# A change to a kernel

A Trainium2 kernel in raw Bass. Each change is traced through the code before it is run; then its result is given, and at the end why.

## The inputs

From the reference program:

~~~python
kernel_name = 'mk_vit_tower_postln_d1_tok_img512_r4_fbab72'
~~~

The reference program's inputs, by name, type and shape:

~~~text
x: float32 [64, 84, 84, 3]
L0_tok_conv_w: float32 [16, 16, 15, 128]
L0_tok_conv_b: float32 [128]
L0_tok_gamma: float32 [128]
L0_tok_beta: float32 [128]
L0_tok_dense_w: float32 [128, 128]
L0_tok_dense_b: float32 [128]
L0_attn_K1_w: float32 [128, 128]
L0_attn_K1_b: float32 [128]
L0_attn_Q1_w: float32 [128, 128]
L0_attn_K2_w: float32 [128, 128]
L0_attn_K2_b: float32 [128]
L0_attn_Q2_w: float32 [128, 128]
L0_attn_V_w: float32 [128, 128]
L0_attn_lambda_q1: float32 [8, 1]
L0_attn_lambda_k1: float32 [8, 1]
L0_attn_lambda_q2: float32 [8, 1]
L0_attn_lambda_k2: float32 [8, 1]
L0_attn_gn_w: float32 [128]
L0_attn_gn_b: float32 [128]
L0_attn_out_w: float32 [128, 128]
L0_attn_out_b: float32 [128]
L0_ffn_gfc1_w: float32 [128, 128]
L0_ffn_gfc1_b: float32 [128]
L0_ffn_gfc2_w: float32 [8, 128]
L0_ffn_gfc2_b: float32 [8]
L0_ffn_W1: float32 [512, 128]
L0_ffn_b1: float32 [512]
L0_ffn_W2: float32 [128, 512]
L0_ffn_b2: float32 [128]
L0_ffn_ln_g: float32 [128]
L0_ffn_ln_b: float32 [128]
L0_ffn_tv_W1: float32 [8, 512, 128]
L0_ffn_tv_b1: float32 [8, 512]
L0_ffn_tv_W2: float32 [8, 128, 512]
L0_ffn_tv_b2: float32 [8, 128]
L0_ffn_tv_ln_g: float32 [8, 128]
L0_ffn_tv_ln_b: float32 [8, 128]
~~~

## The kernel

This version passes the check below. Parts that the changes do not touch are left out, as marked.

~~~python
import concourse.bass as bass
from concourse import mybir
from contextlib import ExitStack
P = 128
NI, NS = 64, 25
NTOK = NI * NS
D, H, HD = 128, 8, 16
F, NE = 512, 8
KT = 8
NP = KT // 2
NSH = 5
TM = 128
ST = 2 * TM
NSTEP = -(-NTOK // ST)
NTILE = -(-NTOK // TM)
NQ = 4
QI, QT = NI // NQ, NTOK // NQ
NG = NI // 4
NC = F // P
PAD = 8
TP = NTOK + PAD
NPS = NG // 2
LAG = 3
NU8 = NG // 2
UI = NI // NU8
# ... lines 26 to 31 stand in the diff
TERMS = [(0, 0), (0, 1), (0, 2), (1, 0), (1, 1), (2, 0)]
RE = NE * NJ
RB = len(TERMS) * RE
R = RB + 3 * NJ
WROW = NC * SJ * P
# ... lines 37 to 39 left out
NR = 4
NK = SJ // NR
KR = (NE + 1) * NJ
G0 = RB - RE
WSLOT = NK * P
# ... lines 45 to 56 left out
def step_tokens(s):
    n = min(ST, NTOK - s * ST)
    return n, min(n, TM), -(-n // TM)
def build(nc, cst_d, wconv_d, xcol_d, tvw_d, sce_d, scb_d, out_d):
# ... lines 61 to 64 left out
    AX = mybir.AxisListType
    ctx = ExitStack()
    with ctx:
        def sb(name, cols, rows=P, dt=f32):
            return ctx.enter_context(nc.sbuf_tensor(name, [rows, cols], dt))
        def sem(name):
            return ctx.enter_context(nc.semaphore(name))
        cst = sb("cst", NCONST)
        arena = sb("arena", 2 * NI * P)
        hid = sb("hid", NC * TP)
        wrow = sb("wrow", NC * WSLOT)
        rowc = sb("rowc", 3 + NJ)
# ... lines 77 to 83 stand in the diff
        PS = ctx.enter_context(nc.psum_tensor("PS", [P, 8, 512], f32))
        def C(name, rows=P):
            a, b = COL[name]
            return cst[0:rows, a:b]
# ... lines 88 to 99 left out
        vtok = take(NG * D).rearrange("p (g c) -> p g c", g=NG)
        E = take(ES * UC).rearrange("p (u c) -> p u c", u=ES)
        prob = take(2 * 4 * H * 32).rearrange("p (n g h k) -> p n g h k", n=2, g=4, h=H)
        kE = hid[:, 0:2 * 2 * H * UI * NS].rearrange("p (s b h i k) -> p s b h i k", s=2, b=2, h=H, i=UI)
# ... lines 104 to 118 stand in the diff
        wr = sb("wr", ES * UX)
        lamw = sb("lamw", UX)
        lprod = sb("lprod", 2 * H)
        lexp = sb("lexp", 2 * H)
# ... lines 123 to 138 stand in the diff
        cst_loaded = sem("cst_loaded")
        wrow_loaded = [sem(f"wrow_loaded{i}") for i in range(NC)]
# ... lines 141 to 143 left out
        weff_ready = sem("weff_ready")
# ... lines 145 to 161 stand in the diff
        probs_zeroed = sem("probs_zeroed")
# ... lines 163 to 166 left out
        v_done = sem("v_done")
        v_ready = [sem("v_ready_act"), sem("v_ready_dve")]
        lprod_ready = sem("lprod_ready")
# ... lines 170 to 176 stand in the diff
        exp_done = sem("exp_done")
# ... lines 178 to 185 left out
        o_ready = sem("o_ready")
        gsum_done = sem("gsum_done")
        gmean_done = sem("gmean_done")
        gcent_done = sem("gcent_done")
# ... lines 190 to 200 stand in the diff
        gfc2_done = sem("gfc2_done")
# ... lines 202 to 220 left out
        aff_part = sem("aff_part")
# ... lines 222 to 237 stand in the diff
            return 2 * (i - i % 2) + i % 2 + (4 * LAG + 2 if L == 3 else 0)
        def merge_bank(n):
            return 4 * (n % 2) if n < NQ else 0
        def evac_merged(eng, n, h):
            cc, q = n // NQ, n % NQ
            b = merge_bank(n) + 2 * h
            dst = wflat[cc % 2].rearrange("p (r x) -> p r x", r=NR)[:, 2 * h:2 * h + 2, 512 * q:512 * q + 512]
# ... lines 245 to 254 left out
        def _(sp):
# ... lines 256 to 275 left out
            def load_rows(m, c):
                cols = slice(c * WSLOT, (c + 1) * WSLOT)
                for r in range(NR):
                    tv = tvw_d[2 * m + r % 2].rearrange("(x y) n -> x y n", y=2 * NC)[:, 2 * c + r // 2, 0:HE]
                    sp.dma_start(wrow[32 * r:32 * r + RE, cols], tv).then_inc(wrow_loaded[c], 16)
                    for j in range(NJ):
                        p0 = (j * NC + c) * NK + NR * r
                        base = tvw_d[2 * m:2 * m + 2, p0:p0 + NR, HE:HS].rearrange("h y n -> y h n")
                        dst = wrow[32 * r + RE + j:32 * r + RE + j + 1, cols].rearrange("p (y h n) -> p y h n", y=NR, h=2)
                        sp.dma_start(dst, base).then_inc(wrow_loaded[c], 16)
            def spread_keys(u):
# ... lines 287 to 291 left out
                else:
                    sp.wait_ge(scores_done, u - 1)
# ... lines 294 to 303 stand in the diff
            out_v = out_d.rearrange("(g i q) d -> i q g d", i=4, q=NS)
            for s in range(0, NPS, 2):
                sp.wait_ge(norm_done[3], 2 * (s + 2))
                for i in range(4):
                    src = t5[32 * i:32 * i + NS, s * ST:(s + 2) * ST].rearrange("p (g d) -> p g d", d=D)
                    sp.dma_start(out_v[i][:, 2 * s:2 * s + 4, :], src).then_inc(stored, 16)
            sp.wait_ge(stored, 16 * 4 * (NPS // 2))
        @block.gpsimd
        def _(pool):
            pool.memset(epsc[:, 0:1], 1e-3).then_inc(eps_set, 1)
# ... lines 314 to 321 stand in the diff
                    pool.tensor_tensor(kb[:, 2 * w + m:2 * w + m + 1], C(name), C(mask), ALU.mult).then_inc(kb_ready, 1)
# ... lines 323 to 329 stand in the diff
            pool.wait_ge(eps_set, 3)
# ... lines 331 to 336 left out
            for u in range(NU8):
# ... lines 338 to 345 left out
                pool.tensor_tensor(ev, ev, wr[:, c].unsqueeze(2).to_broadcast([P, UX, NS]), ALU.mult).then_inc(scaled, 1)
                pool.wait_ge(scaled, u + 1)
                if n >= 2:
                    pool.wait_ge(probT_done, n - 1)
# ... lines 350 to 357 stand in the diff
                               lnaff[:, D:2 * D].unsqueeze(1).to_broadcast([P, NG, D]), ALU.add).then_inc(x2b_ready, 1)
            pool.wait_ge(x2b_ready, 1)
            for s in range(NPS):
                pool.wait_ge(norm_done[2], 2 * (s + 1))
                c = slice(s * ST, (s + 1) * ST)
                v = t4[:, c].rearrange("p (t d) -> p t d", d=D)
                pool.tensor_tensor(v, v, lnaff[:, 0:D].unsqueeze(1).to_broadcast([P, 2, D]), ALU.mult).then_inc(aff_part, 1)
                pool.wait_ge(aff_part, s + 1)
# ... lines 366 to 386 stand in the diff
                    z_evac(s - 2)
            def h_evac(c):
                act.wait_ge(dense_done, c + 1)
                act.activation(t2[:, c * QT:(c + 1) * QT], PS[:, c, 0:QT], ACT.Identity, bias=C("dense_b")).then_inc(h_ready, 1)
# ... lines 391 to 397 left out
            for c in range(NQ):
                act.wait_ge(proj_done[0], c + 1)
                act.activation(qT[0][:, c * QT:(c + 1) * QT], PS[:, 4, 0:QT], ACT.Copy).then_inc(proj_ready[0], 1)
                act.wait_ge(proj_done[3], c + 1)
                src = PS[:, 7, 0:QT].rearrange("p (u k) -> p u k", u=2)
# ... lines 403 to 408 stand in the diff
                act.wait_ge(v_done, v + 1)
                act.activation(vtok[:, 4 * v:4 * v + 4, :], PS[:, 4 + v, :].rearrange("p (g c) -> p g c", g=4), ACT.Copy).then_inc(v_ready[0], 1)
            def o_part(k):
                h = k % 2
                act.wait_ge(pv_done, k + 1)
                if k >= 2:
# ... lines 415 to 468 stand in the diff
                    act.wait_ge(htrans_done, i - NQ + 1)
                act.activation(t1[:, (i % NQ) * 512:(i % NQ + 1) * 512].rearrange("p (g j s) -> p g j s", j=NJ, s=SJ),
                               PS[:, 4 + i % 2, :].rearrange("p (g s j) -> p g j s", j=NJ, s=SJ), ACT.Copy).then_inc(htok_ready, 1)
# ... lines 472 to 490 left out
            def last_rstd(j):
# ... lines 492 to 498 left out
                act.activation(rsl[:, slot(j)], sdl[:, slot(j)], ACT.Exp, scale=-0.5).then_inc(last_rstd_done, 1)
            def last_norm(L, s, dst):
                act.wait_ge(shift_done, s + 1 if L == 2 else s + LAG + 1)
                for t in range(2):
# ... lines 503 to 510 stand in the diff
                    last_norm(3, j - 1 - LAG, t5)
                if j < NPS:
                    last_norm(2, j, t4)
            last_norm(3, NPS - 1, t5)
        @block.vector
        def _(dve):
            for i in range(KT // 2):
                k = slice(2 * i, 2 * i + 2)
# ... lines 519 to 557 stand in the diff
                dve.wait_ge(proj_done[1], c + 1)
                src = PS[:, 5, 0:QT].rearrange("p (u k) -> p u k", u=2)
                for m, mask in enumerate(("even", "odd")):
                    dve.tensor_scalar(kX[:, 2 * c:2 * c + 2, 0, m, :], src, C(mask), kb[:, m:m + 1],
# ... lines 562 to 588 left out
            def prob_transpose(n):
                dve.wait_ge(prob_done, 2 * (n + 1))
                if n >= 2:
                    dve.wait_ge(pv_done, 2 * (n - 1))
                dve.transpose(probT[:, n % 2].rearrange("p g h q -> p (g h q)"),
                              prob[:, n % 2].rearrange("p g h k -> p (g h k)")).then_inc(probT_done, 1)
            oT = t1[:, 0:NTOK].rearrange("p (n g i q) -> p n i g q", n=NQ, g=4, i=4)
            def o_sum(k):
                n, h = k // 2, k % 2
                dve.wait_ge(otmp_done, k + 1)
                for i in (2 * h, 2 * h + 1):
# ... lines 600 to 626 stand in the diff
            dve.wait_ge(neglam_ready, 1)
            dve.tensor_scalar(neglam[:, H:2 * H], neglam[:, 0:H], -0.2, None, ALU.add).then_inc(neglam_ready, 1)
            soft_shift(1)
# ... lines 630 to 635 stand in the diff
                if u in (3, 5, 7):
# ... lines 637 to 672 stand in the diff
            dve.wait_ge(gate1_done, 1)
            for j in range(NJ):
                dve.tensor_scalar(gates[:, :].rearrange("p (b j) -> p j b", j=NJ)[:, j], gate1, rowc[:, 3 + j:4 + j], None,
                                  ALU.mult).then_inc(gates_ready, 1)
# ... lines 677 to 700 left out
            def residual(q):
                dve.wait_ge(ffn_done, q + 1)
                c = slice(q * 512, (q + 1) * 512)
                by_slice = [v.rearrange("p (g j s) -> p g j s", j=NJ, s=SJ) for v in (t4[:, c], t6[:, c])]
                dve.tensor_tensor(by_slice[0], PS[:, 4 + q, :].rearrange("p (g s j) -> p g j s", j=NJ, s=SJ),
                                  by_slice[1], ALU.add).then_inc(res_ready, 1)
# ... lines 707 to 718 left out
            for j in range(NPS + LAG + 1):
# ... lines 720 to 726 left out
                if LAG <= j < NPS + LAG:
                    dve.wait_ge(aff_done, j - LAG + 1)
# ... lines 729 to 741 stand in the diff
                for t in range(nt):
                    for k in range(2 * j, 2 * j + 2):
                        if s == 0 and t == 0 and k == 2 * j:
                            pe.wait_ge(weff_ready, j + 1)
                        mm = pe.matmul(PS[0:rows, s, t * TM:(t + 1) * TM], xs(s)[:, k, t * TM:t * TM + rows], weff[:, k, :],
# ... lines 747 to 752 left out
            for j in range(NP - 1):
                for s in range(NSTEP):
                    conv(s, j)
            for s in range(NSTEP):
                conv(s, NP - 1)
# ... lines 758 to 776 stand in the diff
                for w, name in enumerate(("q1", "k1", "q2", "k2")):
                    if c >= 1:
                        pe.wait_ge(proj_ready[w], (2 if w in (1, 3) else 1) * c)
                    pe.matmul(PS[:, 4 + w, 0:QT], C(name), t2[:, c * QT:(c + 1) * QT], start=True, stop=True).then_inc(proj_done[w], 1)
# ... lines 781 to 800 left out
            def values(k):
                n, h = k // 2, k % 2
                pe.wait_ge(probT_done, n + 1)
                if k >= 2:
                    pe.wait_ge(o_ready, 2 * (k - 1))
                for i in (2 * h, 2 * h + 1):
                    for g in range(4):
                        for r in range(4):
                            mm = pe.matmul(PS[32 * r:32 * r + 32, 4 + i, g * 2 * NS:(g + 1) * 2 * NS],
# ... lines 810 to 816 stand in the diff
            for u in range(2, 6):
# ... lines 818 to 820 left out
            values(0)
            scores(6)
            values(1)
# ... lines 824 to 896 stand in the diff
            mm.then_inc(gfc2_done, 1)
            keep_clock(5, 0)
# ... lines 899 to 904 stand in the diff
                    k = n if n > NQ else n - 1
                    pe.wait_ge(merged[0], k)
                    pe.wait_ge(merged[1], k)
                for k in range(4):
                    w = slice((cc % NC) * WSLOT + (4 * q + k) * P, (cc % NC) * WSLOT + (4 * q + k + 1) * P)
                    for r in range(NR):
                        mm = pe.matmul(PS[:, merge_bank(n) + r, :].rearrange("p (b k j) -> p k b j", k=4, j=NJ)[:, k], wrow[32 * r:32 * r + KR, w],
                                       gates[32 * r:32 * r + KR, :], start=True, stop=True)
                mm.then_inc(merge_done, 1)
            def hidden_transpose(i):
# ... lines 915 to 919 left out
                for g in range(4):
                    c = (i % NQ) * 512 + g * P
                    mm = pe.transpose(PS[:, 6 + i % 2, g * P:(g + 1) * P], t1[:, c:c + P], ident)
                mm.then_inc(htrans_done, 1)
            def apply1(c, q):
                i = NQ * c + q
                if i >= 2:
                    pe.wait_ge(htok_ready, i - 1)
# ... lines 928 to 934 stand in the diff
            def apply2(c, q):
                if q == 0:
                    pe.wait_ge(hid_ready, NQ * (c + 1))
                if c == 0:
                    if q < 2:
                        pe.wait_ge(htok_ready, NQ * NC - 1 + q)
# ... lines 941 to 947 stand in the diff
                          tvb[:, F:F + D].rearrange("p (j s) -> p s j", j=NJ), start=(c == 0), stop=False, skip_group_check=True)
                for b in range(QI):
                    im = q * QI + b
                    mm = pe.matmul(PS[32 * (b % 4):32 * (b % 4) + 32, 4 + q, (b // 4) * D:(b // 4 + 1) * D],
# ... lines 952 to 1008 left out
    for name, src in (("q1", "Q1"), ("k1", "K1"), ("q2", "Q2"), ("k2", "K2"), ("v", "V"), ("o", "out")):
# ... lines 1010 to 1028 left out
    for name, src in (("gamma", "tok_gamma"), ("beta", "tok_beta"), ("dense_b", "tok_dense_b"), ("k1_b", "attn_K1_b"),
                      ("k2_b", "attn_K2_b"), ("gn_w", "attn_gn_w"), ("gn_b", "attn_gn_b"), ("out_b", "attn_out_b"),
                      ("gfc1_b", "ffn_gfc1_b")):
# ... lines 1032 to 1036 left out
    put("slice", np.tile(np.eye(NJ, dtype=f4), (R // NJ, 1)))
# ... lines 1038 to 1071 left out
    cols = [KT * ST * s for s in range(NSTEP)] + [KT * NTOK]
# ... lines 1073 to 1079 left out
~~~

## The check

Each version is built for the chip and then run in the instruction-level simulator with its race detector on. The run must end, and the outputs must be finite and agree with the reference within bounds. A version can fail by a data race, a semaphore race, a deadlock, NaN or inf, wrong values, a read of memory that it has not written, or a refusal by the build. The simulator fills memory that was never written with NaN and refuses most reads of bytes that still belong to an earlier tile.

## Change 1, to the kernel above

~~~diff
--- before.py
+++ after.py
@@ -26,6 +26,7 @@
 UC = 2 * 2 * H * NS
 UX = 2 * 2 * H
 EXPS = 6
+IB = 32
 ES = 3
 NJ = 2
 SJ = P // NJ
@@ -77,7 +78,7 @@
         tvb = sb("tvb", F + D, KR)
         t1 = sb("t1", NG * P)
         t2 = sb("t2", TP)
-        t3 = sb("t3", TP)
+        t3 = sb("t3", NI * IB)
         t4 = sb("t4", NG * P)
         t5 = sb("t5", NG * P)
         t6 = sb("t6", NG * P)
@@ -104,15 +105,20 @@
         kEd = hid[:, 0:2 * 2 * H * UI * NS].rearrange("p (s b r c) -> p s b r c", s=2, b=2, r=4)
         probT = t6[:, 0:2 * 4 * H * 32].rearrange("p (n g h q) -> p n g h q", n=2, g=4, h=H)
         otmp = t5[:, NTOK:NTOK + QT].rearrange("p (i g q) -> p i g q", i=4, g=4)
-        gns = t3[:, 0:4 * NI].rearrange("p (a b) -> p a b", a=4)
         wm = [arena[:, i * NI * P:(i + 1) * NI * P].rearrange("p (x b y) -> p b x y", x=NR * NQ, b=NI) for i in range(2)]
         wflat = [arena[:, i * NI * P:(i + 1) * NI * P] for i in range(2)]
         hidv = hid[:, :].rearrange("p (c n) -> p c n", c=NC)
         b1m = t4[:, 0:NC * NI].rearrange("p (c b) -> p c b", c=NC)
-        gate1 = t4[:, 256:256 + NI]
-        ghsum = t4[:, 448:448 + NI]
+        gate1 = t4[:, TP:TP + NI]
+        ghsum = t4[:, TP + NI:TP + 2 * NI]
         gtok = t5[0:KR, 0:NI * 32].rearrange("p (b q) -> p b q", b=NI)
         gates = sb("gates", NJ * NI)
+        gns = sb("gns", 4 * NI)[:, :].rearrange("p (a b) -> p a b", a=4)
+        avg = sb("avg", P)
+        cmat = sb("cmat", P)
+        oc = sb("oc", P)
+        osum = sb("osum", 1)
+        cob = sb("cob", 1)
         mx = sb("mx", ES * UX)
         sm = sb("sm", ES * UX)
         rec = sb("rec", ES * UX)
@@ -123,16 +129,15 @@
         neglam = sb("neglam", 2 * H)
         kb = sb("kb", 4)
         epsc = sb("epsc", 2)
-        obias = sb("obias", 1)
         lnaff = sb("lnaff", 2 * D)
         mvl = sb("mvl", 8 * (NPS + LAG))
         sdl = sb("sdl", 4 * (NPS + LAG))
         rsl = sb("rsl", 4 * (NPS + LAG))
         nms = sb("nms", 4 * (NPS + LAG))
-        st = [sb(f"st{i}", NG * 6) for i in range(4)]
-        mv = [sb(f"mv{i}", NG * 2) for i in range(2)]
-        sd = [sb(f"sd{i}", NG) for i in range(2)]
-        rs = [sb(f"rs{i}", NG) for i in range(2)]
+        st = {L: sb(f"st{L}", NG * 6) for L in (0, 2, 3)}
+        mv = sb("mv", NG * 2)
+        sd = sb("sd", NG)
+        rs = sb("rs", NG)
         w_loaded = [sem(f"w_loaded{i}") for i in range(KT // 2)]
         x_loaded = [[sem(f"x_loaded{i}_{j}") for i in range(NSTEP)] for j in range(NP)]
         first_loaded = sem("first_loaded")
@@ -145,17 +150,24 @@
         conv_done = sem("conv_done")
         eps_set = sem("eps_set")
         root_warm = sem("root_warm")
-        stats_done = [sem(f"stats_done{i}") for i in range(4)]
-        aggr_done = [sem(f"aggr_done{i}") for i in range(4)]
-        sd_done = [sem(f"sd_done{i}") for i in range(2)]
-        rstd_done = [sem(f"rstd_done{i}") for i in range(2)]
-        norm_done = [sem(f"norm_done{i}") for i in range(4)]
-        trans_done = [sem(f"trans_done{i}") for i in range(3)]
+        avg_set = sem("avg_set")
+        cmat_ready = sem("cmat_ready")
+        osum_ready = sem("osum_ready")
+        oc_ready = sem("oc_ready")
+        cobias_done = sem("cobias_done")
+        cob_ready = sem("cob_ready")
+        xpads_set = sem("xpads_set")
+        hpads_set = sem("hpads_set")
+        stats_done = {L: sem(f"stats_done{L}") for L in (0, 2, 3)}
+        aggr_done = {L: sem(f"aggr_done{L}") for L in (0, 2, 3)}
+        sd_done = sem("sd_done")
+        rstd_done = sem("rstd_done")
+        norm_done = {L: sem(f"norm_done{L}") for L in (0, 2, 3)}
+        trans_done = sem("trans_done")
         z_ready = sem("z_ready")
         dense_done = sem("dense_done")
         h_ready = sem("h_ready")
         small_done = sem("small_done")
-        obias_ready = sem("obias_ready")
         lnaff_ready = sem("lnaff_ready")
         kb_ready = sem("kb_ready")
         pads_set = sem("pads_set")
@@ -170,7 +182,6 @@
         lexp_ready = sem("lexp_ready")
         neglam_ready = sem("neglam_ready")
         lamw_ready = sem("lamw_ready")
-        hb_ready = sem("hb_ready")
         scores_done = sem("scores_done")
         max_done = sem("max_done")
         shifted = sem("shifted")
@@ -190,11 +201,17 @@
         gsq_done = sem("gsq_done")
         gsqsum_done = sem("gsqsum_done")
         gvar_done = sem("gvar_done")
-        gsd_done = sem("gsd_done")
+        gln_done = sem("gln_done")
         grstd_done = sem("grstd_done")
         xn_ready = sem("xn_ready")
         attn_done = sem("attn_done")
+        rsq_ready = sem("rsq_ready")
+        rvar_done = sem("rvar_done")
+        rln_ready = sem("rln_ready")
+        rrstd_ready = sem("rrstd_ready")
         x2_ready = sem("x2_ready")
+        x2_turned = sem("x2_turned")
+        x2t_ready = sem("x2t_ready")
         gfc1_done = sem("gfc1_done")
         gh_ready = sem("gh_ready")
         ghsum_done = sem("ghsum_done")
@@ -222,16 +239,19 @@
         aff_done = sem("aff_done")
         ident = C("ident")
         steps_for = [-(-min(NTOK, QT * (c + 1)) // ST) for c in range(NQ)]
-        bank2 = [0, 1, 2, 4, 5, 6, 7, 3]
-        gbank = [bank2[2 * c] for c in range(NQ)]
-        HT, HI = NTOK // 2, NI // 2
-        gmean = [PS[:, 3, 2 * i * HI:(2 * i + 1) * HI] for i in range(2)]
-        gvar = [PS[:, 3, (2 * i + 1) * HI:(2 * i + 2) * HI] for i in range(2)]
-        def tiles(L, s):
-            if L == 0:
-                n, rows, nt = step_tokens(s)
-                return n, rows, nt, min(2 * s + nt, NTILE)
-            return ST, P, 2, 2 * s + 2
+        def ebank(q):
+            return q % 2
+        def spare(q, i):
+            return PS[:, ebank(q), QT + i * QI:QT + (i + 1) * QI]
+        def cols(q):
+            return slice(q * QT, (q + 1) * QT)
+        def by_image(t, q):
+            return t[:, q * QT:(q + 1) * QT].rearrange("p (b k) -> p b k", k=NS)
+        def x2_tokens(q):
+            return t3[:, q * QI * IB:(q + 1) * QI * IB].rearrange("p (b k) -> p b k", k=IB)[:, :, 0:NS]
+        def tiles(s):
+            n, rows, nt = step_tokens(s)
+            return n, rows, nt, min(2 * s + nt, NTILE)
         def slot(j):
             return slice(4 * j + (2 if j >= NPS else 0), 4 * j + (4 if j >= LAG else 2))
         def last_tile(L, i):
@@ -294,10 +314,11 @@
                 for r in range(4):
                     f = slice(32 * r, 32 * r + 32)
                     sp.dma_start(kEd[f, u % 2, :, r, :], kX[f, u].rearrange("p b m k -> p b (m k)")).then_inc(keys_spread[u % 2], 16)
-            for c in range(NC):
+            for c in range(NC - 1):
                 load_rows(0, c)
             for u in range(NU8):
                 spread_keys(u)
+            load_rows(0, NC - 1)
             for c in range(NC):
                 sp.wait_ge(merge_done, NQ * (c + 1))
                 load_rows(1, c)
@@ -314,8 +335,11 @@
             pool.memset(epsc[:, 1:2], 1e-5).then_inc(eps_set, 1)
             pool.memset(t2[:, NTOK:NTOK + PAD], 0.0).then_inc(pads_set, 1)
             pool.memset(lamw[:, :], 1.0).then_inc(eps_set, 1)
-            pool.memset(t3[:, NTOK:TP], 0.0).then_inc(pads_set, 1)
+            pool.memset(t3[:, :].rearrange("p (b k) -> p b k", k=IB)[:, :, NS:IB], 0.0).then_inc(xpads_set, 1)
+            pool.memset(avg[:, :], 1.0 / D).then_inc(avg_set, 1)
             pool.memset(rowc[:, :], 0.0).then_inc(rowc_zeroed, 1)
+            pool.wait_ge(first_loaded, 16)
+            pool.tensor_scalar(cmat[:, :], ident, -1.0 / D, None, ALU.add).then_inc(cmat_ready, 1)
             pool.wait_ge(cst_loaded, 16)
             for w, name in enumerate(("k1_b", "k2_b")):
                 for m, mask in enumerate(("even", "odd")):
@@ -323,7 +347,6 @@
             pool.wait_ge(conv_done, NSTEP)
             for b in range(2):
                 pool.memset(qT[b][:, NTOK:TP], 0.0).then_inc(pads_set, 1)
-            pool.memset(t4[:, NTOK:TP], 0.0).then_inc(pads_set, 1)
             for i in range(2):
                 pool.memset(kEd[:, i], 0.0).then_inc(spread_zeroed, 1)
             pool.wait_ge(neglam_ready, 2)
@@ -350,8 +373,8 @@
                 e4 = E[:, slot, :].rearrange("p (g b h k) -> p g b h k", g=2, b=2, k=NS)
                 pool.tensor_tensor(prob[:, n % 2, g:g + 2, :, 0:NS], e4[:, :, 0], e4[:, :, 1],
                                    ALU.add).then_inc(prob_done, 1)
-            pool.wait_ge(trans_done[1], NPS)
-            pool.memset(hidv[:, :, NTOK:TP], 0.0).then_inc(pads_set, 1)
+            pool.wait_ge(scores_done, NU8)
+            pool.memset(hidv[:, :, NTOK:TP], 0.0).then_inc(hpads_set, 1)
             pool.wait_ge(htrans_done, NQ * NC)
             pool.wait_ge(lnaff_ready, 1)
             pool.tensor_tensor(t1[:, :].rearrange("p (t d) -> p t d", d=D), t6[:, :].rearrange("p (t d) -> p t d", d=D),
@@ -366,21 +389,21 @@
                 pool.tensor_tensor(t4[:, c], t4[:, c], t1[:, c], ALU.add).then_inc(aff_done, 1)
         @block.scalar
         def _(act):
-            def ln_sd(L, s, eps):
-                n, rows, nt, end = tiles(L, s)
-                act.wait_ge(aggr_done[L], end)
-                if L == 1 and s == 0:
+            def ln_sd(s):
+                n, rows, nt, end = tiles(s)
+                act.wait_ge(aggr_done[0], end)
+                if s == 0:
                     act.wait_ge(root_warm, 1)
-                v = mv[L][0:rows, :].rearrange("p (t x) -> p t x", x=2)[:, 2 * s:2 * s + nt, 1]
-                act.activation(sd[L][0:rows, 2 * s:2 * s + nt], v, ACT.Sqrt, bias=epsc[0:rows, eps:eps + 1]).then_inc(sd_done[L], 1)
+                v = mv[0:rows, :].rearrange("p (t x) -> p t x", x=2)[:, 2 * s:2 * s + nt, 1]
+                act.activation(sd[0:rows, 2 * s:2 * s + nt], v, ACT.Sqrt, bias=epsc[0:rows, 0:1]).then_inc(sd_done, 1)
             act.wait_ge(eps_set, 2)
-            act.activation(sd[1][:, 0:2], epsc[:, :], ACT.Sqrt).then_inc(root_warm, 1)
+            act.activation(sd[:, 0:2], epsc[:, :], ACT.Sqrt).then_inc(root_warm, 1)
             def z_evac(s):
                 n = step_tokens(s)[0]
-                act.wait_ge(trans_done[0], s + 1)
+                act.wait_ge(trans_done, s + 1)
                 act.activation(t1[:, s * ST:s * ST + n], PS[:, s, 0:n], ACT.Identity, bias=C("beta"), scale=C("gamma")).then_inc(z_ready, 1)
             for s in range(NSTEP):
-                ln_sd(0, s, 0)
+                ln_sd(s)
                 if s == 0:
                     act.wait_ge(first_loaded, 16)
                 if s >= 2:
@@ -403,6 +426,8 @@
                 for m, mask in enumerate(("even", "odd")):
                     act.activation(kX[:, 2 * c:2 * c + 2, 1, m, :], src, ACT.Identity,
                                    bias=kb[:, 2 + m:3 + m], scale=C(mask)).then_inc(proj_ready[3], 1)
+            act.add_instruction(mybir.InstLoadActFuncSet(name=nc.get_next_instruction_name(), act_func_set_id=EXPS,
+                                                         engine=mybir.EngineType.Activation))
             act.wait_ge(lprod_ready, 2)
             act.activation(lexp[:, :], lprod[:, :], ACT.Exp).then_inc(lexp_ready, 1)
             def v_evac(v):
@@ -415,54 +440,66 @@
                     act.wait_ge(o_ready, 2 * (k - 1))
                 src = PS[:, 4 + 2 * h:6 + 2 * h, 0:4 * 2 * NS].rearrange("p i (g m q) -> p i g m q", g=4, m=2)[:, :, :, 0, :]
                 act.activation(otmp[:, 2 * h:2 * h + 2], src, ACT.Copy, scale=C("even")).then_inc(otmp_done, 1)
-            def group_square(hf):
-                c = slice(hf * HT, (hf + 1) * HT)
-                act.wait_ge(gcent_done, hf + 1)
-                act.activation(t5[:, c], t4[:, c], ACT.Square).then_inc(gsq_done, 1)
-            def group_sd(hf):
-                act.wait_ge(gvar_done, hf + 1)
-                act.activation(gns[:, 2, hf * HI:(hf + 1) * HI], gvar[hf], ACT.Sqrt, bias=epsc[:, 1:2]).then_inc(gsd_done, 1)
+            def group_square(q):
+                act.wait_ge(gcent_done, q + 1)
+                act.activation(t5[:, cols(q)], t4[:, cols(q)], ACT.Square).then_inc(gsq_done, 1)
+            def group_rstd(q):
+                b = slice(q * QI, (q + 1) * QI)
+                act.wait_ge(gvar_done, q + 1)
+                act.activation(gns[:, 2, b], spare(q, 1), ACT.Ln, bias=epsc[:, 1:2]).then_inc(gln_done, 1)
+                act.wait_ge(gln_done, q + 1)
+                act.activation(gns[:, 3, b], gns[:, 2, b], ACT.Exp, scale=-0.5).then_inc(grstd_done, 1)
+            def r_square(q):
+                act.wait_ge(attn_done, q + 1)
+                act.wait_ge(cob_ready, 1)
+                act.activation(t5[:, cols(q)], PS[:, ebank(q), 0:QT], ACT.Square, bias=cob[:, :]).then_inc(rsq_ready, 1)
+            def r_rstd(q):
+                act.wait_ge(rvar_done, q + 1)
+                act.activation(t4[:, cols(q)], PS[:, 2 + q % 2, 0:QT], ACT.Ln, bias=epsc[:, 1:2]).then_inc(rln_ready, 1)
+                act.wait_ge(rln_ready, q + 1)
+                act.activation(t4[:, cols(q)], t4[:, cols(q)], ACT.Exp, scale=-0.5).then_inc(rrstd_ready, 1)
+            def gate_relu(q):
+                act.wait_ge(gfc1_done, q + 1)
+                act.activation(t5[:, cols(q)], PS[:, 2 + q % 2, 0:QT], ACT.Relu, bias=C("gfc1_b")).then_inc(gh_ready, 1)
+            def x2_evac(q):
+                act.wait_ge(x2_turned, q + 1)
+                act.activation(t6[:, q * 4 * TM:(q + 1) * 4 * TM], PS[:, 4 + q, :], ACT.Copy).then_inc(x2t_ready, 1)
             for u in range(NU8):
                 act.wait_ge(shifted, u + 1)
                 act.activation(E[:, u % ES, :], E[:, u % ES, :], ACT.Exp, scale=HD ** -0.5).then_inc(exp_done, 1)
                 if u < 2:
                     v_evac(2 * u)
-                if u == 2:
-                    act.wait_ge(obias_ready, 1)
-                    act.wait_ge(v_done, NQ)
-                    act.activation(t2[:, 0:NTOK], t2[:, 0:NTOK], ACT.Identity, bias=obias[:, :]).then_inc(hb_ready, 1)
                 if u >= 5:
                     o_part(u - 5)
+            group_square(0)
             o_part(3)
-            group_square(0)
+            group_rstd(0)
             o_part(4)
+            group_square(1)
             o_part(5)
-            group_sd(0)
+            group_rstd(1)
+            r_square(0)
+            r_square(1)
+            r_rstd(0)
+            r_rstd(1)
             o_part(6)
             o_part(7)
-            group_square(1)
-            ln_sd(1, 0, 1)
-            ln_sd(1, 1, 1)
-            group_sd(1)
-            ln_sd(1, 2, 1)
-            def x2_evac(s):
-                act.wait_ge(trans_done[1], s + 1)
-                src = PS[:, bank2[s], 0:ST].rearrange("p (b q) -> p b q", q=32)[:, :, 0:NS]
-                act.activation(t3[:, s * 8 * NS:(s + 1) * 8 * NS].rearrange("p (b q) -> p b q", q=NS), src, ACT.Copy).then_inc(x2_ready, 1)
-            def gate_relu(c):
-                act.wait_ge(gfc1_done, c + 1)
-                act.activation(t5[:, c * QT:(c + 1) * QT], PS[:, gbank[c], 0:QT], ACT.Relu, bias=C("gfc1_b")).then_inc(gh_ready, 1)
-            for s in range(NPS):
-                if s >= 3:
-                    ln_sd(1, s, 1)
-                if s >= 2:
-                    x2_evac(s - 2)
+            group_square(2)
             gate_relu(0)
-            x2_evac(NPS - 2)
+            group_rstd(2)
+            group_square(3)
             gate_relu(1)
-            x2_evac(NPS - 1)
+            r_square(2)
+            group_rstd(3)
+            r_rstd(2)
+            r_square(3)
+            x2_evac(0)
+            r_rstd(3)
             gate_relu(2)
+            x2_evac(1)
             gate_relu(3)
+            x2_evac(2)
+            x2_evac(3)
             def htok_evac(i):
                 act.wait_ge(pre_done, i + 1)
                 if i >= NQ:
@@ -503,8 +540,6 @@
                     i = 2 * s + t
                     c, k = slice(i * TM, (i + 1) * TM), last_tile(L, i)
                     act.activation(dst[:, c], t4[:, c], ACT.Identity, bias=nms[:, k:k + 1], scale=rsl[:, k:k + 1]).then_inc(norm_done[L], 1)
-            act.add_instruction(mybir.InstLoadActFuncSet(name=nc.get_next_instruction_name(), act_func_set_id=EXPS,
-                                                         engine=mybir.EngineType.Activation))
             for j in range(NPS + LAG):
                 last_rstd(j)
                 if j > LAG:
@@ -519,39 +554,36 @@
                 dve.wait_ge(w_loaded[i], 16)
                 v = w5.rearrange("p (k g d) -> p k d g", k=KT, g=NSH)[:, k]
                 dve.tensor_reduce(weff[:, k, :], v, AX.X, ALU.add).then_inc(weff_ready, 1)
-            def ln_stats(L, s, src):
-                n, rows, nt, end = tiles(L, s)
+            def ln_stats(s):
+                n, rows, nt, end = tiles(s)
                 for t in range(nt):
                     i = 2 * s + t
-                    dve.bn_stats(st[L][0:rows, 6 * i:6 * i + 6], src(t, rows)).then_inc(stats_done[L], 1)
+                    dve.bn_stats(st[0][0:rows, 6 * i:6 * i + 6], PS[0:rows, s, t * TM:(t + 1) * TM]).then_inc(stats_done[0], 1)
                 for t in range(nt):
                     i = 2 * s + t
-                    dve.wait_ge(stats_done[L], i + 1)
-                    dve.bn_aggr(mv[L][0:rows, 2 * i:2 * i + 2], st[L][0:rows, 6 * i:6 * i + 6]).then_inc(aggr_done[L], 1)
-            def ln_norm(L, s, src, dst):
-                n, rows, nt, end = tiles(L, s)
-                dve.wait_ge(sd_done[L], s + 1)
-                dve.reciprocal(rs[L][0:rows, 2 * s:2 * s + nt], sd[L][0:rows, 2 * s:2 * s + nt]).then_inc(rstd_done[L], 1)
-                dve.wait_ge(rstd_done[L], s + 1)
+                    dve.wait_ge(stats_done[0], i + 1)
+                    dve.bn_aggr(mv[0:rows, 2 * i:2 * i + 2], st[0][0:rows, 6 * i:6 * i + 6]).then_inc(aggr_done[0], 1)
+            def ln_norm(s):
+                n, rows, nt, end = tiles(s)
+                dve.wait_ge(sd_done, s + 1)
+                dve.reciprocal(rs[0:rows, 2 * s:2 * s + nt], sd[0:rows, 2 * s:2 * s + nt]).then_inc(rstd_done, 1)
+                dve.wait_ge(rstd_done, s + 1)
                 for t in range(nt):
                     i = 2 * s + t
-                    dve.tensor_scalar(dst[0:rows, i * TM:(i + 1) * TM], src(t, rows), mv[L][0:rows, 2 * i:2 * i + 1],
-                                      rs[L][0:rows, i:i + 1], ALU.subtract, ALU.mult).then_inc(norm_done[L], 1)
-            def bank_tile(b):
-                return lambda t, rows: PS[0:rows, b, t * TM:(t + 1) * TM]
+                    dve.tensor_scalar(t6[0:rows, i * TM:(i + 1) * TM], PS[0:rows, s, t * TM:(t + 1) * TM], mv[0:rows, 2 * i:2 * i + 1],
+                                      rs[0:rows, i:i + 1], ALU.subtract, ALU.mult).then_inc(norm_done[0], 1)
             for s in range(NSTEP + 1):
                 if s < NSTEP:
                     dve.wait_ge(conv_done, s + 1)
-                    ln_stats(0, s, bank_tile(s))
+                    ln_stats(s)
                 if s >= 1:
-                    ln_norm(0, s - 1, bank_tile(s - 1), t6)
+                    ln_norm(s - 1)
             dve.wait_ge(cst_loaded, 16)
             lam = C("lam")
             for i in range(2):
                 dve.tensor_tensor(lprod[:, i * H:(i + 1) * H], lam[:, 2 * i * H:(2 * i + 1) * H],
                                   lam[:, (2 * i + 1) * H:(2 * i + 2) * H], ALU.mult).then_inc(lprod_ready, 1)
             dve.wait_ge(small_done, 1)
-            dve.tensor_scalar(obias[:, :], PS[:, 7, 0:1], C("out_b"), None, ALU.add).then_inc(obias_ready, 1)
             dve.tensor_copy(lnaff[:, :], PS[:, 7, 128:128 + 2 * D]).then_inc(lnaff_ready, 1)
             dve.wait_ge(kb_ready, 4)
             for c in range(NQ):
@@ -600,27 +632,31 @@
                     src = PS[:, 4 + i, 0:4 * 2 * NS].rearrange("p (g m q) -> p g m q", g=4, m=2)[:, :, 1, :]
                     dve.scalar_tensor_tensor(out=oT[:, n, i], in0=src, scalar=C("odd"), in1=otmp[:, i],
                                              op0=ALU.mult, op1=ALU.add).then_inc(o_ready, 1)
-            def by_image(t, hf):
-                return t[:, hf * HT:(hf + 1) * HT].rearrange("p (b k) -> p b k", k=NS)
-            def group_sum(hf):
-                dve.wait_ge(o_ready, 8 * (hf + 1))
-                dve.tensor_reduce(gns[:, 0, hf * HI:(hf + 1) * HI], by_image(t1, hf), AX.X, ALU.add).then_inc(gsum_done, 1)
-            def group_centre(hf):
-                dve.wait_ge(gmean_done, hf + 1)
-                dve.tensor_tensor(by_image(t4, hf), by_image(t1, hf), gmean[hf].unsqueeze(2).to_broadcast([P, HI, NS]),
+            def group_sum(q):
+                dve.wait_ge(o_ready, 4 * (q + 1))
+                dve.tensor_reduce(gns[:, 0, q * QI:(q + 1) * QI], by_image(t1, q), AX.X, ALU.add).then_inc(gsum_done, 1)
+            def group_centre(q):
+                dve.wait_ge(gmean_done, q + 1)
+                dve.tensor_tensor(by_image(t4, q), by_image(t1, q), spare(q, 0).unsqueeze(2).to_broadcast([P, QI, NS]),
                                   ALU.subtract).then_inc(gcent_done, 1)
-            def group_square_sum(hf):
-                dve.wait_ge(gsq_done, hf + 1)
-                dve.tensor_reduce(gns[:, 1, hf * HI:(hf + 1) * HI], by_image(t5, hf), AX.X, ALU.add).then_inc(gsqsum_done, 1)
-            def group_scale(hf):
-                b = slice(hf * HI, (hf + 1) * HI)
-                dve.wait_ge(gsd_done, hf + 1)
-                dve.reciprocal(gns[:, 3, b], gns[:, 2, b]).then_inc(grstd_done, 1)
-                dve.wait_ge(grstd_done, hf + 1)
-                v = by_image(t4, hf)
-                dve.wait_ge(gcent_done, hf + 1)
-                dve.scalar_tensor_tensor(out=v, in0=v, scalar=C("gn_w"), in1=gns[:, 3, b].unsqueeze(2).to_broadcast([P, HI, NS]),
+            def group_square_sum(q):
+                dve.wait_ge(gsq_done, q + 1)
+                dve.tensor_reduce(gns[:, 1, q * QI:(q + 1) * QI], by_image(t5, q), AX.X, ALU.add).then_inc(gsqsum_done, 1)
+            def group_scale(q):
+                dve.wait_ge(grstd_done, q + 1)
+                dve.wait_ge(gcent_done, q + 1)
+                v = by_image(t4, q)
+                dve.scalar_tensor_tensor(out=v, in0=v, scalar=C("gn_w"),
+                                         in1=gns[:, 3, q * QI:(q + 1) * QI].unsqueeze(2).to_broadcast([P, QI, NS]),
                                          op0=ALU.mult, op1=ALU.mult).then_inc(xn_ready, 1)
+            def x2_scale(q):
+                dve.wait_ge(rrstd_ready, q + 1)
+                dve.wait_ge(xpads_set, 1)
+                dve.scalar_tensor_tensor(out=x2_tokens(q), in0=PS[:, ebank(q), 0:QT].rearrange("p (b k) -> p b k", k=NS), scalar=cob[:, :],
+                                         in1=by_image(t4, q), op0=ALU.add, op1=ALU.mult).then_inc(x2_ready, 1)
+            def gate_sum(q):
+                dve.wait_ge(gh_ready, q + 1)
+                dve.tensor_reduce(ghsum[:, q * QI:(q + 1) * QI], by_image(t5, q), AX.X, ALU.add).then_inc(ghsum_done, 1)
             soft_shift(0)
             dve.wait_ge(lexp_ready, 1)
             dve.tensor_tensor(neglam[:, 0:H], lexp[:, H:2 * H], lexp[:, 0:H], ALU.subtract).then_inc(neglam_ready, 1)
@@ -630,6 +666,10 @@
             soft_sum(0)
             v_evac(1)
             v_evac(3)
+            dve.tensor_reduce(osum[:, :], C("o"), AX.X, ALU.add).then_inc(osum_ready, 1)
+            dve.wait_ge(osum_ready, 1)
+            dve.scalar_tensor_tensor(out=oc[:, :], in0=osum[:, :].to_broadcast([P, P]), scalar=-1.0 / D, in1=C("o"),
+                                     op0=ALU.mult, op1=ALU.add).then_inc(oc_ready, 1)
             for u in range(2, NU8):
                 soft_shift(u)
                 soft_sum(u - 1)
@@ -637,36 +677,40 @@
                     prob_transpose((u - 3) // 2)
                 if u >= 5:
                     o_sum(u - 5)
+                if u == 6:
+                    group_sum(0)
             soft_sum(NU8 - 1)
+            dve.wait_ge(cobias_done, 1)
+            dve.tensor_copy(cob[:, :], PS[:, 1, 448:449]).then_inc(cob_ready, 1)
+            group_centre(0)
             o_sum(3)
-            group_sum(0)
-            group_centre(0)
-            prob_transpose(3)
-            o_sum(4)
-            o_sum(5)
+            group_sum(1)
             group_square_sum(0)
             group_scale(0)
+            group_centre(1)
+            o_sum(4)
+            group_square_sum(1)
+            o_sum(5)
+            group_scale(1)
+            group_sum(2)
+            prob_transpose(3)
+            x2_scale(0)
+            x2_scale(1)
+            group_centre(2)
             o_sum(6)
             o_sum(7)
-            group_sum(1)
-            def attn_stats(s):
-                dve.wait_ge(attn_done, s + 1)
-                ln_stats(1, s, bank_tile(bank2[s]))
-            attn_stats(0)
-            group_centre(1)
-            attn_stats(1)
-            group_square_sum(1)
-            attn_stats(2)
-            group_scale(1)
-            for s in range(NPS + 1):
-                if 3 <= s < NPS:
-                    attn_stats(s)
-                if s >= 1:
-                    ln_norm(1, s - 1, bank_tile(bank2[s - 1]), t6)
-            for c in range(NQ):
-                dve.wait_ge(gh_ready, c + 1)
-                dve.tensor_reduce(ghsum[:, c * QI:(c + 1) * QI], t5[:, c * QT:(c + 1) * QT].rearrange("p (b k) -> p b k", k=NS),
-                                  AX.X, ALU.add).then_inc(ghsum_done, 1)
+            group_sum(3)
+            group_square_sum(2)
+            gate_sum(0)
+            group_centre(3)
+            group_scale(2)
+            gate_sum(1)
+            group_square_sum(3)
+            group_scale(3)
+            x2_scale(2)
+            x2_scale(3)
+            gate_sum(2)
+            gate_sum(3)
             dve.wait_ge(gfc2_done, 1)
             dve.wait_ge(rows_loaded, 16 * (NR + 2))
             dve.tensor_scalar(gate1, PS[:, 1, 0:NI], 1.0 / NS, rowc[:, 0:1], ALU.mult, ALU.add).then_inc(gate1_done, 1)
@@ -729,13 +773,13 @@
                     last_stats(3, j - LAG)
         @block.tensor
         def _(pe):
-            def transposes(L, s, bank, src):
-                n, rows, nt, end = tiles(L, s)
-                pe.wait_ge(norm_done[L], end)
+            def transposes(s):
+                n, rows, nt, end = tiles(s)
+                pe.wait_ge(norm_done[0], end)
                 for t in range(nt):
                     i = 2 * s + t
-                    mm = pe.transpose(PS[:, bank, t * TM:t * TM + rows], src[0:rows, i * TM:(i + 1) * TM], ident[0:rows, 0:rows])
-                mm.then_inc(trans_done[L], 1)
+                    mm = pe.transpose(PS[:, s, t * TM:t * TM + rows], t6[0:rows, i * TM:(i + 1) * TM], ident[0:rows, 0:rows])
+                mm.then_inc(trans_done, 1)
             def conv(s, j):
                 n, rows, nt = step_tokens(s)
                 pe.wait_ge(x_loaded[j][s], 16)
@@ -758,19 +802,17 @@
                 if s == 1:
                     pe.wait_ge(first_loaded, 16)
                 if s >= 2:
-                    transposes(0, s - 2, s - 2, t6)
+                    transposes(s - 2)
                 if s == NSTEP - 2:
                     dense(0)
             dense(1)
-            transposes(0, NSTEP - 2, NSTEP - 2, t6)
+            transposes(NSTEP - 2)
             dense(2)
-            transposes(0, NSTEP - 1, NSTEP - 1, t6)
+            transposes(NSTEP - 1)
             pe.wait_ge(cst_loaded, 16)
-            pe.matmul(PS[:, 7, 0:1], C("o"), C("gn_b"), start=True, stop=True)
             pe.matmul(PS[:, 7, 128:256], C("coef", NE + 1), C("ln_g", NE + 1), start=True, stop=True)
             pe.matmul(PS[:, 7, 256:384], C("coef", NE + 1), C("ln_b", NE + 1), start=True, stop=True).then_inc(small_done, 1)
             dense(3)
-            pe.wait_ge(obias_ready, 1)
             pe.wait_ge(lnaff_ready, 1)
             for c in range(NQ):
                 pe.wait_ge(h_ready, c + 1)
@@ -810,7 +852,7 @@
                                            vtok[32 * i:32 * i + 32, 4 * n + g, 32 * r:32 * r + 32],
                                            probT[32 * i:32 * i + 32, n % 2, g, 2 * r:2 * r + 2, 0:NS], start=True, stop=True)
                 mm.then_inc(pv_done, 1)
-            pe.wait_ge(pads_set, 5)
+            pe.wait_ge(pads_set, 3)
             scores(0)
             scores(1)
             v_proj()
@@ -824,73 +866,84 @@
             scores(7)
             values(2)
             values(3)
-            def group_mean(hf):
-                pe.wait_ge(gsum_done, hf + 1)
-                if hf == 0:
+            def group_mean(q):
+                pe.wait_ge(gsum_done, q + 1)
+                if q < 2:
+                    pe.wait_ge(shifted, NU8 - 1)
+                    if q == 1:
+                        pe.wait_ge(cob_ready, 1)
+                else:
+                    pe.wait_ge(x2_ready, q - 1)
+                pe.matmul(spare(q, 0), C("gnsum"), gns[:, 0, q * QI:(q + 1) * QI], start=True, stop=True).then_inc(gmean_done, 1)
+            def group_var(q):
+                pe.wait_ge(gsqsum_done, q + 1)
+                pe.matmul(spare(q, 1), C("gnsum"), gns[:, 1, q * QI:(q + 1) * QI], start=True, stop=True).then_inc(gvar_done, 1)
+            def out_bias():
+                pe.wait_ge(oc_ready, 1)
+                pe.wait_ge(cmat_ready, 1)
+                pe.wait_ge(shifted, NU8 - 1)
+                pe.matmul(PS[:, 1, 448:449], cmat[:, :], C("out_b"), start=True, stop=False)
+                pe.matmul(PS[:, 1, 448:449], oc[:, :], C("gn_b"), start=False, stop=True).then_inc(cobias_done, 1)
+            def residual(q):
+                pe.wait_ge(gln_done, q + 1)
+                pe.matmul(PS[:, ebank(q), 0:QT], cmat[:, :], t2[:, cols(q)], start=True, stop=False)
+            def out_proj(q):
+                pe.wait_ge(xn_ready, q + 1)
+                pe.matmul(PS[:, ebank(q), 0:QT], oc[:, :], t4[:, cols(q)], start=False, stop=True).then_inc(attn_done, 1)
+            def r_var(q):
+                pe.wait_ge(rsq_ready, q + 1)
+                if q < 2:
                     pe.wait_ge(shifted, NU8)
+                    pe.wait_ge(avg_set, 1)
                 else:
-                    pe.wait_ge(gsd_done, hf)
-                pe.matmul(gmean[hf], C("gnsum"), gns[:, 0, hf * HI:(hf + 1) * HI], start=True, stop=True).then_inc(gmean_done, 1)
-            def group_var(hf):
-                pe.wait_ge(gsqsum_done, hf + 1)
-                pe.matmul(gvar[hf], C("gnsum"), gns[:, 1, hf * HI:(hf + 1) * HI], start=True, stop=True).then_inc(gvar_done, 1)
-            def out_rows(s):
-                for g in range(2):
-                    for i in range(4):
-                        yield g, ((2 * s + g) * 4 + i) * NS, PS[32 * i:32 * i + 32, bank2[s], g * D:(g + 1) * D]
-            def residual(s):
-                for g, c, o in out_rows(s):
-                    pe.matmul(o, t2[:, c:c + 32], ident, start=(g == 0), stop=False, skip_group_check=True)
-            def out_proj(s):
-                for g, c, o in out_rows(s):
-                    mm = pe.matmul(o, t4[:, c:c + 32], C("o"), start=False, stop=True, skip_group_check=True)
-                mm.then_inc(attn_done, 1)
-            def gate_hidden(c):
-                pe.wait_ge(x2_ready, 2 * c + 2)
-                pe.matmul(PS[:, gbank[c], 0:QT], C("gfc1"), t3[:, c * QT:(c + 1) * QT], start=True, stop=True).then_inc(gfc1_done, 1)
-            pe.wait_ge(hb_ready, 1)
-            pe.wait_ge(shifted, NU8 - 1)
-            residual(0)
-            residual(1)
-            values(4)
-            group_mean(0)
-            values(5)
-            residual(2)
-            values(6)
-            group_var(0)
-            values(7)
-            pe.wait_ge(xn_ready, 1)
-            out_proj(0)
-            pe.wait_ge(o_ready, 14)
-            residual(3)
-            group_mean(1)
-            out_proj(1)
-            out_proj(2)
-            residual(4)
-            group_var(1)
-            pe.wait_ge(o_ready, 16)
-            residual(5)
-            residual(6)
-            pe.wait_ge(xn_ready, 2)
-            for s in range(3, NPS):
-                if s == NPS - 1:
-                    residual(s)
-                out_proj(s)
-                transposes(1, s - 3, bank2[s - 3], t6)
-                if s == 6:
-                    gate_hidden(0)
+                    pe.wait_ge(gh_ready, q - 1)
+                pe.matmul(PS[:, 2 + q % 2, 0:QT], avg[:, :], t5[:, cols(q)], start=True, stop=True).then_inc(rvar_done, 1)
+            def gate_hidden(q):
+                pe.wait_ge(x2_ready, q + 1)
+                pe.matmul(PS[:, 2 + q % 2, 0:QT], C("gfc1"), x2_tokens(q), start=True, stop=True).then_inc(gfc1_done, 1)
+            def x2_turn(q):
+                pe.wait_ge(o_ready, 4 * NQ - 3 + q)
+                for g in range(4):
+                    c = (4 * q + g) * TM
+                    mm = pe.transpose(PS[:, 4 + q, g * TM:(g + 1) * TM], t3[:, c:c + TM], ident)
+                mm.then_inc(x2_turned, 1)
             def keep_clock(n, bank):
                 for _ in range(n):
                     pe.matmul(PS[:, bank, 0:P], ident, ident, start=True, stop=True)
-            transposes(1, NPS - 3, bank2[NPS - 3], t6)
+            out_bias()
+            group_mean(0)
+            group_mean(1)
+            values(4)
+            group_var(0)
+            residual(0)
+            values(5)
+            group_var(1)
+            residual(1)
+            out_proj(0)
+            out_proj(1)
+            r_var(0)
+            r_var(1)
+            values(6)
+            values(7)
+            gate_hidden(0)
+            group_mean(2)
             gate_hidden(1)
-            keep_clock(3, 1)
-            transposes(1, NPS - 2, bank2[NPS - 2], t6)
+            group_var(2)
+            group_mean(3)
+            residual(2)
+            x2_turn(0)
+            out_proj(2)
+            group_var(3)
+            residual(3)
+            x2_turn(1)
+            r_var(2)
+            out_proj(3)
+            r_var(3)
             gate_hidden(2)
-            keep_clock(3, 1)
-            transposes(1, NPS - 1, bank2[NPS - 1], t6)
+            x2_turn(2)
             gate_hidden(3)
-            keep_clock(8, 1)
+            x2_turn(3)
+            keep_clock(6, 0)
             pe.wait_ge(ghsum_done, NQ)
             for r in range(NR):
                 mm = pe.matmul(PS[32 * r:32 * r + KR, 1, 0:NI], C("gfc2")[:, G0:G0 + KR], ghsum, start=True, stop=True)
@@ -899,6 +952,8 @@
             pe.wait_ge(gates_ready, NJ)
             def merge(cc, q):
                 n = NQ * cc + q
+                if n == 1:
+                    pe.wait_ge(x2t_ready, NQ)
                 if q == 0:
                     pe.wait_ge(wrow_loaded[cc % NC], 16 * NR * (1 + NJ) * (cc // NC + 1))
                 if n >= 2:
@@ -928,7 +983,7 @@
                 for b in range(QI):
                     im = q * QI + b
                     mm = pe.matmul(PS[32 * (b % 4):32 * (b % 4) + 32, 4 + i % 2, (b // 4) * P:(b // 4 + 1) * P],
-                                   t3[:, im * NS:im * NS + 32], wm[c % 2][:, im, :], start=True, stop=True)
+                                   t3[:, im * IB:(im + 1) * IB], wm[c % 2][:, im, :], start=True, stop=True)
                 mm.then_inc(pre_done, 1)
                 if i >= 1:
                     hidden_transpose(i - 1)
@@ -941,7 +996,7 @@
                     else:
                         pe.wait_ge(biased, NQ * NC - 3 + q)
                 if c == 0 and q == 0:
-                    pe.wait_ge(pads_set, 6)
+                    pe.wait_ge(hpads_set, 1)
                     pe.wait_ge(gtok_done, 1)
                 im = q * QI + 4 * c
                 pe.matmul(PS[:, 4 + q, c * D:(c + 1) * D], gtok[:, im:im + 4, :].rearrange("p b q -> p (b q)"),
~~~

### Trace

1. Hunks in order.
- IB=32 is new. t3 grows from 1608 to 2048 columns.
- gns leaves t3 for its own 256 columns. gate1 and ghsum move to t4[1608:1672] and t4[1672:1736].
- avg, cmat, oc, osum and cob are added; obias and the L=1 statistics go, and st becomes a dict.
- Semaphores: about a dozen new, several removed or made scalar.
- Helpers ebank (banks 0/1), spare, cols and x2_tokens; bank2 and gmean go.
- SP: `load_rows(0, NC - 1)` goes behind spread_keys.
- Pool: xpads, avg, cmat; the t4 pad is dropped; the hid pads wait on scores_done.
- ACT: an earlier table load, quarter-wise group functions, r_square, r_rstd, x2_evac.
- DVE: quarter-wise order, osum/oc, cob, x2_scale.
- PE: out_bias, centred projection in feature layout, r_var, x2_turn, a merge guard, t3 stride 32.

2. Arithmetic. Is centring by weights equal to the old layer norm? cmat is ident − 1/128, symmetric. oc is o minus its row mean over output columns. So `oc.T @ t4 + cmat @ t2` is the centred residual, and cob adds the centred `out_b + o.T gn_b`, which obias held. avg is all 1/128, so its matmul broadcasts the mean square to every partition; Ln with eps 1e-5 then Exp(−0.5·) is the rstd. The Ln uses epsc column 1, as the old L=1 call did. It matches.

3. Layout. The old t6 tile (2s+g) held image 4·tile+i at partitions 32i. `x2_turn` transposes t3 columns (4q+g)·128, which are images 4(4q+g)+0..3 at 32 columns each, so partition 32i+k again. Columns 25–31 of each image come from the xpads memset, so no NaN enters. Apply1 takes `t3[:, im * IB:(im + 1) * IB]`: 32 columns, last 2016–2047. The size fits.

4. t3 writers: does anything else use t3 between the memset and x2? gns was the alias and is gone. The printed takes are vtok 2048, E 2400, prob 2048; lines 88–99 are left out. The printed code shows no other t3 writer. Order: x2_scale waits xpads_set, and PE reads pads only after x2_ready.

5. PSUM banks 0/1, q=0. out_bias and group_mean(0) wait `shifted, NU8 - 1`, the old guard for banks 0 and 1. group_mean(1) waits cob_ready, so DVE's read of bank 1 column 448 is over. group_var(0) waits gsqsum_done, which follows gsq and gcent, so the mean has been read. residual(0) waits gln_done 1, after ACT's variance read. For q=2, group_mean waits x2_ready 1; x2_scale(0) is the last bank 0 reader and sits behind r_square(0). group_mean(3) waits x2_ready 2. No two engines meet.

6. Accumulation: can a start=True clear bits between residual and out_proj? The PSUM page of the Trainium skill says such a matmul clears the whole bank's bits in its quadrants. Between residual(0) and out_proj(0), PE issues values(5) (banks 6,7), group_var(1) and residual(1) (bank 1). Between residual(1) and out_proj(1): only out_proj(0), bank 0. Between residual(2) and out_proj(2): x2_turn(0), bank 4. Between residual(3) and out_proj(3): x2_turn(1) in bank 5 and r_var(2) in bank 2. No clear intervenes.

7. Banks 2/3. r_var(0) and r_var(1) wait shifted 8. gate_hidden(q) waits x2_ready q+1, hence rrstd_ready, so ACT's Ln read is over. r_var(2) waits gh_ready 1, r_var(3) gh_ready 2, so the Relu read is over.

8. Banks 4–7. x2_turn(q) waits `4 * NQ - 3 + q`: 13, 14, 15, 16. o_sum(6) gives 13 for bank 4 and 14 for bank 5; o_sum(7) gives 15 and 16 for 6 and 7. ACT's o_part precedes each through otmp_done. Later merge(0,1) uses banks 4–7: `if n == 1` waits x2t_ready 4. merge(0,0) uses 0–3, after gates_ready, which follows all gh and x2 reads. keep_clock(6,0) follows gate_hidden(3), so x2_ready 4 holds.

9. SBUF reuse. t6 is fully probT (2048 columns); x2_evac(0) waits x2_turned 1, issued after values(7), and the skill says matmuls complete in program order. t5 cols(q): r_square waits attn_done, after xn_ready and the square sum; gate_relu waits gfc1_done, behind r_var on PE. t4 cols(q): r_rstd overwrites after rvar_done, behind out_proj. ghsum and gate1 lie past 1600, outside xn. otmp is t5[1600:2000], outside cols.

10. hid pads. kEd covers 6400 of 6432 hid columns, so pads of chunks 0–2 lie inside it. Pool now waits `scores_done, NU8`, all reads of kEd; spread_keys counts scores_done once per u. apply2 waits hpads_set 1. pads_set now has t2 and two qT memsets, 3, matching `pads_set, 3`.

11. Deadlock, first trips. DVE finishes soft_sum(7) and waits cobias_done; PE needs oc_ready (before u=2), cmat_ready and shifted 7: all earlier. group_mean(1) needs gsum_done 2, which needs o_sum(3), so otmp 4; ACT o_part(3) needs group_square(0), gcent 1, gmean 1: given. values(4) needs probT 3 (u=7) and o_ready 6. group_var(0) then lets group_rstd(0) and DVE scale(0) go. o_sum(5) needs values(5), behind residual(0), gln 1: given.

12. Middle and last trips. prob_transpose(3) needs pv_done 4; values(6) needs probT 4 and o_ready 10, available after o_sum(5)'s 12. x2_scale(0) needs rrstd 1: ACT's r_square(0) needs attn 1, from out_proj(0) on xn 1. group_centre(3) needs gmean 4: gsum 4 after o_sum(7), fed by o_part(7). scale(3) needs grstd 4, gvar 4, gsqsum 4; ACT's r_square(2) in front needs attn 3, PE's out_proj(2) on xn 3, already given. r_var(2) needs gh 1. gate_sum(3) needs gate_relu(3), gfc1 4. No cycle.

13. Operands. x2_scale has one PSUM input, cob as pointer scalar and t4 in SBUF. group_centre has one PSUM input. Pool's tensor_scalar touches SBUF only, after first_loaded, the wait under which PE uses ident. 2-D output against 3-D moving operand already occurs in values. `osum` broadcast to [P, P] has `osum_ready` before it. SP's later row load is covered by wrow_loaded[3].

14. Tables. EXPS now loads before the first Exp. Exp, Ln, Square, Relu, Copy and Identity follow; last_rstd already uses this set for an Exp, and the skill describes a set with exp and ln, cheap functions in every set. The last Sqrt, ln_sd, comes earlier.

15. Space grows by about 921 columns, 3.7 KB; NCONST is not printed, so no total. Left-out uses of removed names cannot be seen.

16. Weighing: no fault found. The riskiest access is x2_evac's write over probT in t6, closed by x2_turned behind values(7); next, the accumulating pairs in banks 0/1, closed by step 6. Residual doubt is left-out lines and space. Forecast: passes.

Verdict before the run: it passes the check (chance of passing: 85 in 100).

### Result

The version passed the check. It also gave the right result on a Trainium2 chip.

## Why change 1 passed

A near version failed with a data race:

~~~text
PsumBankConflict: PSUM bank conflict (core 0): PE WRITE(PS) and the earlier DVE READ(PS) both use PSUM bank 1, partitions 0-31, and nothing orders them: the earlier instruction is DVE instruction #119 and engine PE is only synchronized with DVE instructions through #117.
Prior Instruction I-1033 : DVE TensorCopy wait:S[cobias_done]>=1 out=[dt.float32@cob_set:[[1, 128], [1, 1]]] in=[dt.float32@PS_set+960:[[4096, 128], [1, 1]]]  update:S[cob_ready]++1
[cut]
~~~

From that version to this one:

~~~diff
--- before.py
+++ after.py
@@ -681,10 +681,10 @@
                     group_sum(0)
             soft_sum(NU8 - 1)
+            dve.wait_ge(cobias_done, 1)
+            dve.tensor_copy(cob[:, :], PS[:, 1, 448:449]).then_inc(cob_ready, 1)
             group_centre(0)
             o_sum(3)
             group_sum(1)
             group_square_sum(0)
-            dve.wait_ge(cobias_done, 1)
-            dve.tensor_copy(cob[:, :], PS[:, 1, 448:449]).then_inc(cob_ready, 1)
             group_scale(0)
             group_centre(1)
@@ -871,4 +871,6 @@
                 if q < 2:
                     pe.wait_ge(shifted, NU8 - 1)
+                    if q == 1:
+                        pe.wait_ge(cob_ready, 1)
                 else:
                     pe.wait_ge(x2_ready, q - 1)
@@ -885,6 +887,4 @@
             def residual(q):
                 pe.wait_ge(gln_done, q + 1)
-                if q == 1:
-                    pe.wait_ge(cob_ready, 1)
                 pe.matmul(PS[:, ebank(q), 0:QT], cmat[:, :], t2[:, cols(q)], start=True, stop=False)
             def out_proj(q):
~~~

The easiest place to break is PSUM bank 1. `out_bias()` leaves the bias in column 448 and DVE copies it out with `dve.tensor_copy(cob[:, :], PS[:, 1, 448:449])`. `group_mean(1)` writes `spare(1, 0)`, columns 400 to 415 of the same bank. The columns are disjoint, but the PSUM skill page has two engines collide by bank and quadrant, not by address.

In this version `if q == 1:` with `pe.wait_ge(cob_ready, 1)` stands before the matmul of `group_mean(1)`, so DVE's read has completed.

The near version put that wait only in `residual(1)`, which PE issues later. There `group_mean(1)` waited on `gsum_done` 2 and `shifted`; DVE's copy came after `group_sum(1)` and `group_square_sum(0)`. The message names the read (`PS_set+960`, which is 512 + 448, bank 1) and says PE is synchronized only through DVE #117, while the copy is #119. The part printed does not name the PE instruction: `group_mean(1)` is likely, with #117 the reduce of `group_sum(1)`.

Moving the copy ahead of `group_centre(0)` makes `cob_ready` come earlier; with the old place and the new wait: not run. Later writers of bank 1 follow on PE, behind the same wait.

The trace in hindsight. The forecast was right. Step 5 decided it: "group_mean(1) waits cob_ready, so DVE's read of bank 1 column 448 is over" is exactly the order the near version lacked. Step 6 closes the accumulation pairs and steps 11 and 12 the wait cycles.

The growth recounts to 921 columns (440 + 256 + 384 + 1 − 160). The pass settles step 15's doubts about space and left-out uses of removed names. Step 14 took set 6 to hold both Ln and Exp, which the printed code does not show; the right result on the chip is consistent with it but does not prove it, since the skill has a compiler pass that loads a set where one is needed. Step 4 also rested on left-out lines for other writers of `t3`.

To carry over. When a small PSUM result is parked in unused columns of a bank, check that the first later matmul into that bank, whatever its columns, waits for the other engine's read; a wait on a later matmul leaves the earlier one unguarded.
